# A change to a kernel

A Trainium2 kernel in Tile for eight cores. Each change is traced through the code before it is run; then its result is given, and at the end why.

## The inputs

From the reference program:

~~~python
kernel_name = 'mk_recurrent_d1_jaxref_r2_4894c2'
_drawn_inputs = setup_float32
def setup_float32(seed: int=0):
    np.random.seed(seed)
    _w = jnp.asarray
    def _L0_attn_setup():
        import jax, jax.numpy as jnp
        import numpy as np
        LN_EPS = 1e-05
        key = jax.random.key(0)
        ks = jax.random.split(key, 5)
        B, S, E, H = (4, 512, 512, 16)
        sd = E ** (-0.5)
        return {'x': jax.random.normal(ks[0], (B, S, E), jnp.float32), 'Wq': jax.random.normal(ks[1], (E, E), jnp.float32) * sd, 'Wk': jax.random.normal(ks[2], (E, E), jnp.float32) * sd, 'Wv': jax.random.normal(ks[3], (E, E), jnp.float32) * sd, 'bias_table': jax.random.normal(ks[4], (2 * S - 1, H), jnp.float32) * 0.02, 'ln_gamma': jnp.ones((E,), jnp.float32), 'ln_beta': jnp.zeros((E,), jnp.float32)}
    _L0_attn_in = _L0_attn_setup()
    def _L0_ffn_setup():
        import jax, jax.numpy as jnp
        import numpy as np
        import math
        BETA = 0.9
        THRESHOLD = 1.0
        NUM_STEPS = 5
        ALPHA = 2.0
        @jax.custom_vjp
        def spike_fn(u):
            return (u > 0).astype(u.dtype)
        def _spike_fwd(u):
            return (spike_fn(u), u)
        def _spike_bwd(u, g):
            s = jnp.pi / 2.0 * ALPHA * u
            return (g * (ALPHA / 2.0) / (1.0 + s * s),)
        spike_fn.defvjp(_spike_fwd, _spike_bwd)
        key = jax.random.key(0)
        k1, k2, k3 = jax.random.split(key, 3)
        n_embd = 512
        x = jax.random.normal(k1, (4, 1024, n_embd), dtype=jnp.float32)
        W_fc = jax.random.normal(k2, (4 * n_embd, n_embd), dtype=jnp.float32) / math.sqrt(n_embd)
        W_proj = jax.random.normal(k3, (n_embd, 4 * n_embd), dtype=jnp.float32) / math.sqrt(4 * n_embd)
        return {'x': x, 'W_fc': W_fc, 'W_proj': W_proj}
    _L0_ffn_in = _L0_ffn_setup()
    _d = {'L0_attn_x': _L0_attn_in['x'], 'L0_attn_Wq': _L0_attn_in['Wq'], 'L0_attn_Wk': _L0_attn_in['Wk'], 'L0_attn_Wv': _L0_attn_in['Wv'], 'L0_attn_bias_table': _L0_attn_in['bias_table'], 'L0_attn_ln_gamma': _L0_attn_in['ln_gamma'], 'L0_attn_ln_beta': _L0_attn_in['ln_beta'], 'L0_ffn_W_fc': _L0_ffn_in['W_fc'], 'L0_ffn_W_proj': _L0_ffn_in['W_proj']}
    _x0 = _d['L0_attn_x']
    _d['L0_attn_x'] = jax.random.normal(jax.random.fold_in(jax.random.key(0), 1), (8, 1024, 512), dtype=_x0.dtype)
    del _x0
    return _d
def setup_float32(seed=0):
    import zlib
    import numpy as np
    out = dict(_drawn_inputs(seed))
    spreads = {'L0_attn_ln_gamma': (1.0, 0.2), 'L0_attn_ln_beta': (0.0, 0.1)}
    factors = {'L0_attn_Wq': 6.036, 'L0_attn_Wk': 5.863}
    for name, (base, spread) in spreads.items():
        noise = np.random.default_rng([zlib.crc32(name.encode()), seed]).standard_normal(out[name].shape)
        drawn = base * np.exp(spread * noise) if base else spread * noise
        out[name] = jnp.asarray(drawn.astype(out[name].dtype))
    for name, factor in factors.items():
        out[name] = (out[name] * factor).astype(out[name].dtype)
    return out
def setup_inputs():
    return {k: jnp.asarray(v).astype(jnp.bfloat16) for k, v in setup_float32(0).items()}
~~~

## The kernel

This version passes the check below.

~~~python
import contextlib
from collections import deque
import numpy as np
import concourse.bass as bass
import concourse.tile as tile
from concourse import mybir
from concourse.masks import make_identity
BF = mybir.dt.bfloat16
F32 = mybir.dt.float32
I32 = mybir.dt.int32
U16 = mybir.dt.uint16
AF = mybir.ActivationFunctionType
ALU = mybir.AluOpType
PSUM = bass.MemoryType.PSUM
DRAM = bass.MemoryType.DRAM
S, E, H, D, F = 1024, 512, 16, 32, 2048
NB, EK, FT = 8, 4, 16
SCALE = E ** -0.5
LN_EPS = 1e-5
SHIFT = 4.0
SUM_LO, SUM_HI = 1e-30, 1e30
XW = 1152
TABW = 1280
ENGINES = [getattr(mybir.EngineType, e) for e in ("PE", "DVE", "Activation", "Pool", "SP")]
MESH = ("core_a", "core_b", "hbm")
def input_shard_spec():
    return {
        "L0_attn_x": (MESH, None, None),
        "L0_attn_Wq": (("core_a", "core_b"), "hbm"),
        "L0_attn_Wk": (("core_a", "core_b"), "hbm"),
        "L0_attn_Wv": (("core_a", "core_b"), "hbm"),
        "L0_ffn_W_fc": (MESH, None),
        "L0_ffn_W_proj": (None, MESH),
    }
def _spike_count(y):
    mem = np.float32(0.0)
    count = 0
    for _ in range(5):
        reset = np.float32(1.0) if mem - np.float32(1.0) > 0 else np.float32(0.0)
        mem = np.float32(np.float32(np.float32(0.9) * mem) + y) - reset
        count += int(mem - np.float32(1.0) > 0)
    return count
def _bf16(v):
    bits = np.asarray([v], np.float32).view(np.uint32)
    return ((bits + 0x8000) & 0xFFFF0000).astype(np.uint32).view(np.float32)[0]
def _spike_thresholds():
    found = []
    for k in range(1, 6):
        lo, hi = np.float32(0.0), np.float32(2.0)
        while np.nextafter(lo, hi) < hi:
            mid = np.float32((lo + hi) / np.float32(2.0))
            if _spike_count(mid) >= k:
                hi = mid
            else:
                lo = mid
        found.append(float(lo))
    return found
def kernel(tc, ins, outs):
    nc = tc.nc
    out = outs[0]
    x_in = ins["L0_attn_x"]
    groups = [list(range(8))]
    thresholds = _spike_thresholds()
    rises = []
    levels = [(k / 5.0) / (1.0 + np.exp(-k / 5.0)) for k in range(1, 6)]
    for level in levels:
        rises.append(float(_bf16(level - sum(rises))))
    with contextlib.ExitStack() as stack:
        pool = lambda name, bufs, **kw: stack.enter_context(tc.tile_pool(name=name, bufs=bufs, **kw))
        const = pool("const", 1)
        small = pool("small", 8)
        work = pool("work", 2)
        ppool = pool("p", 26)
        xtoep = pool("xtoep", 2)
        gat = pool("gat", 2)
        dram = pool("dram", 1, space=DRAM)
        sc_pool = pool("sc", 3, space=PSUM)
        misc_pool = pool("misc", 2, space=PSUM)
        def misc(shape, dt=F32):
            return misc_pool.tile(shape, dt, name="misc", tag="misc")
        x_sb = const.tile([128, NB, E], BF, name="x_sb")
        wsh = ppool.tile([128, 3, 256], BF, name="wsh", tag="p")
        for i, nm in enumerate("kqv"):
            nc.scalar.dma_start(out=wsh[:, i, :], in_=ins["L0_attn_W" + nm][:, :])
        for t in range(0, NB, 2):
            nc.sync.dma_start(out=x_sb[:, t:t + 2, :], in_=x_in[0, t * 128:(t + 2) * 128, :].rearrange("(a p) c -> p a c", p=128))
        tab = work.tile([128, 8, H], BF, name="tab", tag="tab", bufs=1)
        rows = 2 * 512 - 1
        nc.sync.dma_start(out=tab[:, 0:7, :], in_=ins["L0_attn_bias_table"][0:896, :].rearrange("(a p) h -> p a h", p=128))
        nc.sync.dma_start(out=tab[0:127, 7, :], in_=ins["L0_attn_bias_table"][896:rows, :])
        fsh = ppool.tile([128, 2, 512], BF, name="fsh", tag="p")
        nc.sync.dma_start(out=fsh[:], in_=ins["L0_ffn_W_fc"][:, :].rearrange("(i p) c -> p i c", p=128))
        psh = ppool.tile([128, 4, 256], BF, name="psh", tag="p")
        nc.sync.dma_start(out=psh[:], in_=ins["L0_ffn_W_proj"][:, :].rearrange("(a p) c -> p a c", p=128))
        gamma = const.tile([128, E], BF, name="gamma")
        beta = const.tile([128, E], BF, name="beta")
        for t, nm in ((gamma, "gamma"), (beta, "beta")):
            nc.sync.dma_start(out=t[:], in_=ins["L0_attn_ln_" + nm][:].unsqueeze(0).broadcast_to([128, E]))
        head = tc.manual_schedule(engines={mybir.EngineType.PE, mybir.EngineType.DVE, mybir.EngineType.Activation})
        head.__enter__()
        ident = const.tile([128, 128], BF, name="ident")
        make_identity(nc, ident[:])
        nexpo = const.tile([128, 1], F32, name="nexpo")
        nc.gpsimd.memset(nexpo[:], -0.5)
        flip = const.tile([128, 128], BF, name="flip")
        negone = const.tile([128, 128], BF, name="negone")
        nc.vector.memset(negone[:], -1.0 / D)
        blk = const.tile([128, 128], BF, name="blk")
        nc.vector.memset(blk[:], 0.0)
        for j in range(4):
            nc.vector.memset(blk[32 * j:32 * j + 32, 32 * j:32 * j + 32], 1.0)
        onecol = const.tile([128, 1], BF, name="onecol")
        nc.vector.memset(onecol[:], 1.0)
        def gather(dst, src):
            with tc.collective(replica_groups=groups, shared_outs=[dst], sems=1) as cc:
                (recv,) = cc.sems
                inc = cc.remote_dma_broadcast_einops(dst, src, remote_sem=recv, repeat="R p f -> S p R f")
                cc.wait_inc(recv, inc, acquire=[dst])
        wq_all = gat.tile([128, 6144], BF, name="wq_all", tag="big")
        wmine = ppool.tile([128, 3, 2, 128], BF, name="wmine", tag="p")
        ps = misc([128, 3, 2, 128], BF)
        for i in range(3):
            for j in range(2):
                nc.tensor.transpose(ps[:, i, j, :], wsh[:, i, j * 128:(j + 1) * 128], ident[:])
            if i == 1:
                nc.scalar.copy(wmine[:, 0:2], ps[:, 0:2])
        nc.scalar.copy(wmine[:, 2], ps[:, 2])
        wkq = wq_all[:, 0:4096].rearrange("p (r f) -> p r f", r=8)
        wv = wq_all[:, 4096:6144].rearrange("p (r f) -> p r f", r=8)
        gather(wkq, wmine[:, 0:2].rearrange("p i j c -> p (i j c)"))
        gather(wv, wmine[:, 2].rearrange("p j c -> p (j c)"))
        kqview = wkq.rearrange("p (a b) (i j c) -> p a b i j c", b=2, i=2, j=2)
        vview = wv.rearrange("p (a b) (j c) -> p a b j c", b=2, j=2)
        def wqkv(nm, g, e):
            return kqview[:, g, e // 2, "kq".index(nm), e % 2, :]
        xnT = const.tile([128, EK, S], BF, name="xnT")
        o_bias = const.tile([128, NB, E], BF, name="o_bias")
        xnR = o_bias[:].rearrange("p (e a) c -> p e (a c)", e=EK)
        def moments(src):
            st = small.tile([128, 6], F32, name="st", tag="st")
            nc.vector.bn_stats(st[:], src)
            return st
        def aggregate(st):
            mv = small.tile([128, 2], F32, name="mv", tag="mv")
            nc.vector.bn_aggr(mv[:], st[:])
            return mv
        def inv_std(mv):
            rstd = small.tile([128, 1], F32, name="rstd", tag="rstd")
            nc.vector.tensor_scalar(rstd[:], mv[:, 1:2], LN_EPS, None, op0=ALU.add)
            nc.gpsimd.tensor_tensor(rstd[:], rstd[:], nexpo[:], op=ALU.pow)
            return rstd
        def norm_in(t, mv, rstd):
            xn = work.tile([128, E], BF, name="xn", tag="xn")
            nc.vector.tensor_scalar(xn[:], x_sb[:, t, :], mv[:, 0:1], rstd[:], op0=ALU.subtract, op1=ALU.mult)
            cols = slice(t * 128, t * 128 + 128)
            ps = sc_pool.tile([128, EK, 128], F32, name="xr", tag="sc")
            for e in range(EK):
                nc.tensor.matmul(ps[:, e, :], xn[:, e * 128:(e + 1) * 128], flip[:], start=e == 0, stop=e == EK - 1)
            nc.scalar.copy(xnR[:, :, cols], ps[:])
            ps = misc([128, EK, 128], BF)
            for e in range(EK):
                nc.tensor.transpose(ps[:, e, :], xn[:, e * 128:(e + 1) * 128], ident[:])
            nc.scalar.copy(xnT[:, :, cols], ps[:])
        st, mvs, rst = {}, {}, {}
        def feed(t):
            if t < NB:
                st[t] = moments(x_sb[:, t, :])
            if t == 0:
                nc.vector.tensor_copy(flip[:], ident[:, ::-1])
            if 0 <= t - 1 < NB:
                mvs[t - 1] = aggregate(st[t - 1])
            if t >= 2:
                norm_in(t - 2, mvs[t - 2], rst[t - 2])
            if 0 <= t - 1 < NB:
                rst[t - 1] = inv_std(mvs[t - 1])
        for t in range(NB):
            feed(t)
        kT = const.tile([128, 4, S], BF, name="kT")
        qT = const.tile([128, 4, S], BF, name="qT")
        kvar = const.tile([128, 4], F32, name="kvar")
        SH = {}
        def proj_k(g):
            ssb = small.tile([128, 2], BF, name="ssb", tag="ssb")
            ss = small.tile([128, 2], F32, name="ss", tag="ss")
            for c in range(2):
                yield 1.05
                ps = misc([128, 512])
                for e in range(EK):
                    nc.tensor.matmul(ps[:], wqkv("k", g, e), xnR[:, e, c * 512:(c + 1) * 512], start=e == 0, stop=e == EK - 1)
                kc = kT[:, g, c * 512:(c + 1) * 512]
                junk = work.tile([128, 512], BF, name="qsq", tag="qsq")
                if g == 0 and c == 1:
                    nc.scalar.activation(junk[:], ps[:], AF.Square, accum_out=ss[:, c:c + 1])
                    nc.vector.tensor_copy(kc, ps[:])
                else:
                    nc.vector.tensor_copy(kc, ps[:])
                    nc.vector.scalar_tensor_tensor(junk[:], kc, 1.0, kc, op0=ALU.mult, op1=ALU.mult, accum_out=ss[:, c:c + 1])
                nc.vector.tensor_copy(ssb[:, c:c + 1], ss[:, c:c + 1])
            yield 0.1
            ps = misc([128, 1])
            for c in range(2):
                nc.tensor.matmul(ps[:], blk[:], ssb[:, c:c + 1], start=c == 0, stop=c == 1)
            nc.vector.tensor_scalar(kvar[:, g:g + 1], ps[:], SHIFT * SHIFT / (D * S), None, op0=ALU.mult)
        def proj_q(g, hf):
            yield 0.0
            yield 1.05
            cols = slice(hf * 512, hf * 512 + 512)
            ps = misc([128, 512])
            for e in range(EK):
                nc.tensor.matmul(ps[:], wqkv("q", g, e), xnT[:, e, cols], start=e == 0, stop=e == EK - 1)
            qsq = work.tile([128, 512], BF, name="qsq", tag="qsq")
            nc.vector.tensor_copy(qT[:, g, cols], ps[:])
            nc.vector.tensor_tensor(qsq[:], qT[:, g, cols], qT[:, g, cols], op=ALU.mult)
            yield 0.27
            ps2 = misc([128, 512])
            nc.tensor.matmul(ps2[:], blk[:], qsq[:], start=True, stop=True)
            sh = work.tile([128, 512], U16, name="shift", tag="shift", bufs=5)
            SH[(g, hf)] = sh[:].bitcast(BF)
            msq = work.tile([128, 512], BF, name="msq", tag="msq", bufs=1)
            nc.vector.tensor_scalar(msq[:], ps2[:], kvar[:, g:g + 1], None, op0=ALU.mult)
            half = work.tile([128, 512], U16, name="half", tag="half", bufs=1)
            nc.vector.tensor_scalar(half[:], msq[:].bitcast(U16), 1, None, op0=ALU.logical_shift_right)
            nc.vector.tensor_scalar(sh[:], half[:], float(0x1FBD), None, op0=ALU.add)
        V1 = const.tile([128, NB, H, 34], BF, name="V1")
        nc.gpsimd.memset(V1[:, :, :, 32:33], 1.0)
        def proj_v(tb):
            yield 1.05
            ps = misc([128, 512])
            for e in range(EK):
                nc.tensor.matmul(ps[:].rearrange("p (a c) -> p a c", a=4), xnR[:, e, tb * 128:(tb + 1) * 128],
                                 vview[:, :, e // 2, e % 2, :], start=e == 0, stop=e == EK - 1)
            nc.vector.tensor_copy(V1[:, tb, :, 0:32], ps[:].rearrange("p (h d) -> p h d", d=32))
        VP = []
        def prefix_v():
            yield 0.0
            Vp = gat.tile([128, NB - 1, E], BF, name="Vp", tag="big")
            VP.append(Vp)
            acc = ppool.tile([128, E], F32, name="vacc", tag="p")
            for i in range(7):
                v = V1[:, i, :, 0:32]
                av = acc[:].rearrange("p (h d) -> p h d", d=32)
                if i == 0:
                    nc.gpsimd.tensor_copy(av, v)
                else:
                    nc.gpsimd.tensor_tensor(av, av, v, op=ALU.add)
                nc.gpsimd.tensor_copy(Vp[:, i, :], acc[:])
        tabd = dram.tile([H, TABW], BF, name="tabd")
        def table():
            yield 0.6
            ps = misc([128, 8, 128], BF)
            for a in range(8):
                n = 128 if a < 7 else 127
                nc.tensor.transpose(ps[0:H, a, 0:n], tab[0:n, a, :], ident[0:n, 0:n])
            tabT = work.tile([H, TABW], BF, name="tabT", tag="tabT", bufs=1)
            flat = ps[0:H].rearrange("p a c -> p (a c)")
            nc.vector.tensor_copy(tabT[:, 0:rows], flat[:, 0:rows])
            nc.vector.tensor_copy(tabT[:, rows:TABW], flat[:, rows - 1:rows].broadcast_to([H, TABW - rows]))
            nc.sync.dma_start(out=tabd[:], in_=tabT[:])
        wfcT = const.tile([128, 8, EK * 256], BF, name="wfcT")
        wpT = const.tile([128, 8, 2 * E], BF, name="wpT")
        def share_fc():
            yield 1.0
            mine = ppool.tile([128, EK, 2, 128], BF, name="fmine", tag="p")
            for i in range(2):
                ps = misc([128, EK, 128], BF)
                for e in range(EK):
                    nc.tensor.transpose(ps[:, e, :], fsh[:, i, e * 128:(e + 1) * 128], ident[:])
                nc.vector.tensor_copy(mine[:, :, i, :], ps[:])
            gather(wfcT[:], mine[:].rearrange("p e i c -> p (e i c)"))
        def share_proj():
            yield 1.0
            mine = ppool.tile([128, 2, 4, 128], BF, name="pmine", tag="p")
            for i in range(2):
                ps = misc([128, 4, 128], BF)
                for a in range(4):
                    nc.tensor.transpose(ps[:, a, :], psh[:, a, i * 128:(i + 1) * 128], ident[:])
                nc.vector.tensor_copy(mine[:, i, :, :], ps[:])
            gather(wpT[:], mine[:].rearrange("p i a c -> p (i a c)"))
        o_sb = const.tile([128, NB, E], BF, name="o_sb")
        started = set()
        CHUNKS = [(0, 4), (4, 2), (6, 1), (7, 1)]
        LAST = NB - 1
        def heads_of(t, pr, sb0, nsb, npr=1):
            return t[:, sb0:sb0 + nsb, pr * 64:(pr + npr) * 64]
        def bias_pair(pr):
            ps = None
            for jj in range(2):
                h = pr * 2 + jj
                xt = xtoep.tile([128, XW], BF, name="xt", tag="xt")
                src = bass.AP(tabd.tensor, tabd.offset + h * TABW, [[1, 128], [1, XW]])
                nc.sync.dma_start(out=xt[:], in_=src)
                yield 0.9
                if jj == 0:
                    ps = misc([128, NB, 2, 32])
                for dd in range(0, -8, -1):
                    nb = NB + dd
                    nc.tensor.matmul(ps[:, 0:nb, jj, :], xt[:, (dd + 7) * 128:(dd + 8) * 128], V1[:, -dd:NB, h, 0:32],
                                     start=dd == 0, stop=False)
                nc.tensor.matmul(ps[:, 1:NB, jj, :], xt[:, 1024:1152], VP[0][:, :, h * 32:h * 32 + 32], start=False, stop=True)
            nc.vector.tensor_copy(o_bias[:, :, pr * 64:pr * 64 + 64], ps[:].rearrange("p s j d -> p s (j d)"))
            started.add(pr)
            for c, (sb0, nsb) in enumerate(CHUNKS):
                if (pr, c) in started:
                    ov = heads_of(o_sb, pr, sb0, nsb)
                    nc.gpsimd.tensor_tensor(ov, ov, heads_of(o_bias, pr, sb0, nsb), op=ALU.add)
        P = {}
        def burst(c, g, b):
            sb0, nsb = CHUNKS[c]
            hf, w, n = sb0 // 4, nsb * 128, 4 // nsb
            off = sb0 * 128 - hf * 512
            pp = [ppool.tile([128, 2, 512], BF, name="p", tag="p") for _ in range(2)]
            sc = [sc_pool.tile([128, 2, 512], F32, name="sc", tag="sc") for _ in range(2)]
            for i in range(n):
                tb = b * n + i
                P[(c, g, tb)] = [(p, i * w) for p in pp]
                for j in range(4):
                    r = slice(32 * j, 32 * j + 32)
                    nc.tensor.matmul(sc[j // 2][:, j % 2, i * w:(i + 1) * w], kT[r, g, tb * 128:(tb + 1) * 128],
                                     qT[r, g, sb0 * 128:sb0 * 128 + w], start=i == 0, stop=False, tile_position=(32 * j, 0))
            for j in range(4):
                r = slice(32 * j, 32 * j + 32)
                nc.tensor.matmul(sc[j // 2][:, j % 2, :].rearrange("p (n w) -> p n w", n=n), negone[r, :],
                                 SH[(g, hf)][r, off:off + w].unsqueeze(1).broadcast_to([32, n, w]),
                                 start=False, stop=True, tile_position=(32 * j, 0))
            for i in range(2):
                nc.scalar.activation(pp[i][:], sc[i][:], AF.Exp, scale=SCALE)
        rsum = const.tile([128, H, NB], F32, name="rsum")
        def pv(c, g, part, parts, late=False):
            sb0, nsb = CHUNKS[c]
            nh = 4 // parts
            h0 = g * 4 + part * nh
            ps = None
            for jj in range(nh):
                if jj * nsb % 4 == 0:
                    yield 0.85
                if ps is None:
                    ps = misc([128, nh, nsb, 33])
                j = part * nh + jj
                for sb in range(nsb):
                    for tb in range(NB):
                        p, o = P[(c, g, tb)][j // 2]
                        nc.tensor.matmul(ps[:, jj, sb, :], p[:, j % 2, o + sb * 128:o + (sb + 1) * 128], V1[:, tb, g * 4 + j, 0:33],
                                         start=tb == 0, stop=tb == NB - 1)
            rs = rsum[:, h0:h0 + nh, sb0:sb0 + nsb]
            nc.vector.tensor_copy(rs, ps[:, :, :, 32])
            rcp = small.tile([128, nh, nsb], F32, name="rcp", tag="rcp")
            nc.vector.reciprocal(rcp[:], rs)
            rb = rcp[:].unsqueeze(3).broadcast_to([128, nh, nsb, 32])
            prs = list(range(h0 // 2, (h0 + nh) // 2))
            ov = heads_of(o_sb, prs[0], sb0, nsb, len(prs)).rearrange("p s (j d) -> p j s d", j=nh)
            if all(pr in started for pr in prs):
                bv = heads_of(o_bias, prs[0], sb0, nsb, len(prs)).rearrange("p s (j d) -> p j s d", j=nh)
                tmp = work.tile([128, nh, nsb, 32], F32, name="tmp", tag="tmp")
                nc.vector.tensor_tensor(tmp[:], ps[:, :, :, 0:32], rb, op=ALU.mult)
                (nc.vector if late else nc.gpsimd).tensor_tensor(ov, bv, tmp[:], op=ALU.add)
            else:
                assert not any(pr in started for pr in prs)
                nc.vector.tensor_tensor(ov, ps[:, :, :, 0:32], rb, op=ALU.mult)
            for pr in prs:
                started.add((pr, c))
            if sb0 == LAST:
                nc.vector.bn_stats(last_st[:, g, :], o_sb[:, LAST, g * 128:g * 128 + 128])
        last_st = const.tile([128, 4, 6], F32, name="last_st")
        hT = {}
        def fc(hf, ft):
            yield 1.05
            if ft % 2 == 0:
                hT[(hf, ft // 2)] = ppool.tile([128, 2, 512], BF, name="hT", tag="p")
            ps = misc([128, 512])
            for e in range(EK):
                nc.tensor.matmul(ps[:], wfcT[:, ft // 2, e * 256 + (ft % 2) * 128:e * 256 + (ft % 2) * 128 + 128],
                                 xnT[:, e, hf * 512:hf * 512 + 512], start=e == 0, stop=e == EK - 1)
            u = work.tile([128, 512], BF, name="u", tag="u")
            dst = hT[(hf, ft // 2)][:, ft % 2, :]
            if hf == 1:
                nc.scalar.activation(u[:], ps[:], AF.Relu)
                nc.vector.tensor_tensor(dst, u[:], u[:], op=ALU.mult)
            else:
                nc.vector.tensor_scalar(u[:], ps[:], 0.0, None, op0=ALU.max)
                nc.gpsimd.tensor_tensor(dst, u[:], u[:], op=ALU.mult)
        G = {}
        def proj(hf, tt):
            ps = None
            for ft in range(FT):
                if ft % 4 == 0:
                    yield 1.05
                if ps is None:
                    ps = misc([128, 512])
                nc.tensor.matmul(ps[:], hT[(hf, ft // 2)][:, ft % 2, tt * 128:(tt + 1) * 128],
                                 wpT[:, ft // 2, (ft % 2) * E:(ft % 2 + 1) * E], start=ft == 0, stop=ft == FT - 1)
            y = ppool.tile([128, 512], F32, name="y", tag="p")
            nc.scalar.copy(y[:], ps[:])
            t = hf * 4 + tt
            gt = work.tile([128, E], BF, name="g", tag="g", bufs=4)
            spikes(y[:], gt[:], 512)
            G[t] = gt
            if t < LAST - 1:
                waiting.append(t)
                finish_waiting()
        def finished(sb):
            gt = G.pop(sb)
            mv = aggregate(moments(o_sb[:, sb, :]))
            rstd = inv_std(mv)
            z = work.tile([128, E], BF, name="z", tag="z")
            fin = gat.tile([128, E], BF, name="fin", tag="fin")
            nc.vector.tensor_scalar(z[:], o_sb[:, sb, :], mv[:, 0:1], rstd[:], op0=ALU.subtract, op1=ALU.mult)
            nc.vector.tensor_tensor(z[:], z[:], gamma[:], op=ALU.mult)
            nc.vector.tensor_tensor(z[:], z[:], beta[:], op=ALU.add)
            nc.vector.tensor_tensor(z[:], z[:], gt[:], op=ALU.mult)
            nc.vector.tensor_tensor(fin[:], z[:], x_sb[:, sb, :], op=ALU.add)
            return fin
        def landing():
            return (spare.pop() if spare else big_tile())[:, 0:8 * E].rearrange("p (r c) -> p r c", r=8)
        def store(sb, every):
            nc.sync.dma_start(out=out[:, sb * 128:(sb + 1) * 128, :].rearrange("r p e -> p r e"), in_=every)
        def finish(sb):
            fin = finished(sb)
            every = landing()
            gather(every, fin[:])
            store(sb, every)
        def spikes(y, gt, n):
            nc.vector.tensor_scalar(gt, y, thresholds[0], float(levels[0]), op0=ALU.is_gt, op1=ALU.mult)
            for k in range(1, 5):
                lv = work.tile([128, 512], BF, name="lv", tag="lv")
                nc.vector.tensor_scalar(lv[:, 0:n], y, thresholds[k], float(levels[k]), op0=ALU.is_gt, op1=ALU.mult)
                nc.vector.tensor_tensor(gt, gt, lv[:, 0:n], op=ALU.max)
        def last_norm(mv, rstd, z):
            nc.vector.tensor_scalar(z[:], o_sb[:, LAST, :], mv[:, 0:1], rstd[:], op0=ALU.subtract, op1=ALU.mult)
            nc.vector.tensor_tensor(z[:], z[:], gamma[:], op=ALU.mult)
            nc.vector.tensor_tensor(z[:], z[:], beta[:], op=ALU.add)
        def last_tiles(prev, c):
            hf, tt = divmod(LAST, 4)
            fin_a = finished(LAST - 1)
            free = wfcT[:].rearrange("p a b -> p (a b)")
            every_a = free[:, 0:8 * E].rearrange("p (r c) -> p r c", r=8)
            every_b = free[:, 8 * E:16 * E].rearrange("p (i r c) -> p i r c", i=2, r=8)
            big = big_tile()
            fin = gat.tile([128, E], BF, name="fin", tag="fin")
            z = work.tile([128, E], BF, name="z", tag="z")
            y = ppool.tile([128, 512], F32, name="y", tag="p")
            cols = [slice(i * 256, i * 256 + 256) for i in range(2)]
            g = {}
            def merge(i):
                t = work.tile([128, 512], BF, name="lv", tag="lv")
                nc.vector.tensor_tensor(t[:, 0:256], z[:, cols[i]], g[i], op=ALU.mult)
                nc.vector.tensor_tensor(fin[:, cols[i]], t[:, 0:256], x_sb[:, LAST, cols[i]], op=ALU.add)
            def proj_half(i):
                ps = misc([128, 256])
                for ft in range(FT):
                    a = (ft % 2) * E + i * 256
                    nc.tensor.matmul(ps[:], hT[(hf, ft // 2)][:, ft % 2, tt * 128:(tt + 1) * 128],
                                     wpT[:, ft // 2, a:a + 256], start=ft == 0, stop=ft == FT - 1)
                nc.scalar.copy(y[:, cols[i]], ps[:])
            def steps(i):
                m = ppool.tile([128, 5, 256], BF, name="steps", tag="steps", bufs=2)
                for k in range(5):
                    nc.vector.tensor_scalar(m[:, k, :], y[:, cols[i]], thresholds[k], rises[k], op0=ALU.is_gt, op1=ALU.mult)
                return m
            def add_steps(i, m):
                ps = sc_pool.tile([128, 256], F32, name="sc", tag="sc")
                for k in range(5):
                    nc.tensor.matmul(ps[:], ident[:], m[:, k, :], start=k == 0, stop=k == 4)
                g[i] = ps[:]
            with tc.collective(replica_groups=groups, shared_outs=[every_a, every_b], sems=3) as cc:
                def send(k, dst, src):
                    return cc.remote_dma_broadcast_einops(dst, src, remote_sem=cc.sems[k], repeat="R p f -> S p R f")
                inc = send(2, every_a, fin_a[:])
                run(pv(*prev, 0, 1, late=True))
                low = check_sums(c)
                proj_half(0)
                flag = read_check(low)
                proj_half(1)
                mv = aggregate(last_st)
                rstd = inv_std(mv)
                m = steps(0)
                add_steps(0, m)
                last_norm(mv, rstd, z)
                bad = load_flag(flag, c)
                with tc.If(bad > 0, preferred_fallthrough_block=True, label=f"sums{c}"):
                    true_max_attention(c, big)
                    mv = aggregate(moments(o_sb[:, LAST, :]))
                    last_norm(mv, inv_std(mv), z)
                m = steps(1)
                add_steps(1, m)
                incs = []
                for i in range(2):
                    merge(i)
                    incs.append(send(i, every_b[:, i], fin[:, cols[i]]))
                cc.wait_inc(cc.sems[2], inc, acquire=[every_a])
                for i in range(2):
                    cc.wait_inc(cc.sems[i], incs[i], acquire=[every_b[:, i]])
            store(LAST - 1, every_a)
            for i in range(2):
                nc.sync.dma_start(out=out[:, LAST * 128:(LAST + 1) * 128, cols[i]].rearrange("r p e -> p r e"), in_=every_b[:, i])
        def check_sums(c):
            sb0, nsb = CHUNKS[c]
            ok = work.tile([128, H, nsb], F32, name="ok", tag="ok", bufs=1)
            rs = rsum[:, :, sb0:sb0 + nsb]
            nc.vector.tensor_scalar(ok[:], rs, SUM_LO, None, op0=ALU.is_ge)
            nc.vector.scalar_tensor_tensor(ok[:], rs, SUM_HI, ok[:], op0=ALU.is_le, op1=ALU.mult)
            low = small.tile([128, 1], BF, name="low", tag="low", bufs=1)
            nc.vector.tensor_reduce(low[:], ok[:], axis=mybir.AxisListType.XY, op=ALU.min)
            return low
        def read_check(low):
            ps = misc([1, 1])
            nc.tensor.matmul(ps[:], low[:], onecol[:], start=True, stop=True)
            flag = small.tile([1, 1], I32, name="flag", tag="flag", bufs=2)
            nc.vector.tensor_scalar(flag[:], ps[:], 127.5, None, op0=ALU.is_lt)
            return flag
        def load_flag(flag, c):
            bad = nc.values_load(flag[0:1, 0:1], min_val=0, max_val=1)
            tc.mark_branch_hint_location(f"sums{c}", bad, engines=ENGINES)
            return bad
        spare = []
        def big_tile():
            return gat.tile([128, 6144], BF, name="big", tag="big")
        def fall_back(bad, c):
            big = big_tile()
            spare.append(big)
            with tc.If(bad > 0, preferred_fallthrough_block=True, label=f"sums{c}"):
                true_max_attention(c, big)
            checked.add(c)
            finish_waiting()
        def true_max_attention(c, slow):
            with tc.For_i(CHUNKS[c][0], sum(CHUNKS[c]), 1) as sb:
                with tc.For_i(0, 4, 1) as g:
                    qs, ks = slow[:, 0:128], slow[:, 128:1152]
                    p, pT = (slow[:, a:a + 1024].rearrange("p (a c) -> p a c", a=2) for a in (1152, 2176))
                    vs = slow[:, 3200:3200 + NB * 4 * 34].rearrange("p (t h d) -> p t h d", t=NB, h=4)
                    on = slow[:, 4288:4416]
                    sc = sc_pool.tile([128, 2, 512], F32, name="sc", tag="sc")
                    aux = sc_pool.tile([128, 1024], F32, name="aux", tag="sc")
                    ps_slow = aux[:, 0:256].bitcast(BF).rearrange("p (i c) -> p i c", i=4)
                    acc = aux[:, 512:545]
                    nc.vector.tensor_copy(qs, qT[:, bass.ds(g, 1), bass.ds(sb * 128, 128)].rearrange("p g c -> p (g c)"))
                    nc.vector.tensor_copy(ks, kT[:, bass.ds(g, 1), :].rearrange("p g c -> p (g c)"))
                    nc.vector.tensor_copy(vs[:, :, :, 0:33], V1[:, :, bass.ds(g * 4, 4), 0:33])
                    for j in range(4):
                        r = slice(32 * j, 32 * j + 32)
                        for i in range(2):
                            nc.tensor.matmul(sc[:, i, :], qs[r, :], ks[r, i * 512:(i + 1) * 512],
                                             start=True, stop=True, tile_position=(32 * j, 0))
                        mx = small.tile([128, 1], F32, name="mx", tag="mx", bufs=1)
                        nc.vector.tensor_reduce(mx[:], sc[:].rearrange("p a c -> p (a c)"), axis=mybir.AxisListType.X, op=ALU.max)
                        nc.vector.tensor_scalar(mx[:], mx[:], -SCALE, None, op0=ALU.mult)
                        nc.scalar.activation(p, sc[:], AF.Exp, scale=SCALE, bias=mx[:])
                        for i in range(2):
                            for k in range(4):
                                nc.tensor.transpose(ps_slow[:, k, :], p[:, i, k * 128:(k + 1) * 128], ident[:])
                            nc.vector.tensor_copy(pT[:, i, :], ps_slow.rearrange("p i c -> p (i c)"))
                        for tb in range(NB):
                            nc.tensor.matmul(acc, pT[:, tb // 4, (tb % 4) * 128:(tb % 4 + 1) * 128], vs[:, tb, j, 0:33],
                                             start=tb == 0, stop=tb == NB - 1)
                        rc = small.tile([128, 1], F32, name="rc", tag="rc", bufs=1)
                        nc.vector.reciprocal(rc[:], acc[:, 32:33])
                        nc.vector.tensor_scalar(on[:, 32 * j:32 * j + 32], acc[:, 0:32], rc[:], None, op0=ALU.mult)
                    sl = (slice(None), bass.ds(sb, 1), bass.ds(g * 128, 128))
                    nc.vector.tensor_tensor(o_sb[sl].rearrange("p s d -> p (s d)"), on, o_bias[sl].rearrange("p s d -> p (s d)"), op=ALU.add)
        def run(gen):
            for _ in gen:
                pass
        waiting = []
        checked = set()
        def chunk_of(sb):
            return next(c for c, (a, n) in enumerate(CHUNKS) if a <= sb < a + n)
        def finish_waiting():
            while waiting and chunk_of(waiting[0]) in checked:
                finish(waiting.pop(0))
        class Filler:
            def __init__(self):
                self.items = deque()
                self.cost = None
                self.gen = None
            def add(self, gen, front=False):
                (self.items.appendleft if front else self.items.append)(gen)
            def spend(self, credit):
                while True:
                    if self.gen is None:
                        if not self.items:
                            return 0.0
                        self.gen = self.items.popleft()
                        self.cost = next(self.gen, None)
                    if self.cost is not None and credit < self.cost * 0.6:
                        return credit
                    if self.cost is not None:
                        credit -= self.cost
                        self.cost = next(self.gen, None)
                    if self.cost is None:
                        self.gen = None
        def weave(*gens):
            live = list(gens)
            pending = [next(g, None) for g in live]
            while any(p is not None for p in pending):
                for i, g in enumerate(live):
                    if pending[i] is not None:
                        yield pending[i]
                        pending[i] = next(g, None)
        def seq(*gens):
            for g in gens:
                yield from g
        def step(gen, n=1):
            for _ in range(n):
                next(gen, None)
        head.__exit__(None, None, None)
        order = tc.manual_schedule(engines={mybir.EngineType.PE})
        order.__enter__()
        k0, q0 = proj_k(0), proj_q(0, 0)
        step(k0)
        step(q0, 2)
        step(k0)
        feed(NB)
        step(q0)
        feed(NB + 1)
        step(k0)
        run(k0)
        run(q0)
        run(proj_v(0))
        run(proj_v(1))
        fill = Filler()
        fill.add(share_fc())
        fill.add(share_proj())
        fill.add(weave(proj_k(1), proj_q(1, 0), seq(*[proj_v(tb) for tb in range(2, 5)])))
        fill.add(weave(proj_k(2), proj_q(2, 0), seq(*[proj_v(tb) for tb in range(5, 8)])))
        fill.add(prefix_v())
        fill.add(table())
        fill.add(weave(proj_k(3), proj_q(3, 0), seq(fc(0, 0), fc(0, 1), fc(0, 2))))
        for g in range(4):
            fill.add(weave(proj_q(g, 1), seq(fc(0, 3 + 2 * g), fc(0, 4 + 2 * g))))
        for pr in range(8):
            fill.add(bias_pair(pr))
            if pr < 5:
                fill.add(fc(0, 11 + pr))
        for tt in range(4):
            fill.add(proj(0, tt))
        for ft in range(FT):
            fill.add(fc(1, ft))
        for tt in range(3):
            fill.add(proj(1, tt))
        credit = 0.0
        prev = None
        pending = None
        for c, (sb0, nsb) in enumerate(CHUNKS):
            for g in range(4):
                attn = iter(())
                for b in range(2 * nsb):
                    burst(c, g, b)
                    if b == 0 and prev is not None:
                        parts = max(1, CHUNKS[prev[0]][1] // 2)
                        attn = seq(*[pv(*prev, i, parts, prev[0] == 3) for i in range(parts)])
                    credit += 2.05
                    for _ in range(2 if b == 0 else 1):
                        cost = next(attn, None)
                        credit -= cost or 0.0
                    slot = 2 * nsb * g + b
                    if pending is not None:
                        if slot == 1:
                            if nsb < 4:
                                run(attn)
                            low = check_sums(pending)
                        if slot == 2:
                            flag = read_check(low)
                        if slot == 3:
                            assert all(pr in started for pr in range(8))
                            fall_back(load_flag(flag, pending), pending)
                            pending = None
                    credit = fill.spend(credit)
                run(attn)
                prev = (c, g)
            pending = c
        fill.spend(1e9)
        order.__exit__(None, None, None)
        tail = tc.manual_schedule(engines={mybir.EngineType.PE, mybir.EngineType.DVE, mybir.EngineType.Pool, mybir.EngineType.Activation})
        tail.__enter__()
        last_tiles(prev, pending)
        tail.__exit__(None, None, None)
~~~

## The check

Each version is built for the chip and then run in the instruction-level simulator with its race detector on. The run must end, and the outputs must be finite and agree with the reference within bounds. A version can fail by a data race, a semaphore race, a deadlock, NaN or inf, wrong values, a read of memory that it has not written, or a refusal by the build. The simulator fills memory that was never written with NaN and refuses most reads of bytes that still belong to an earlier tile. Tile gives a tile its slot at its first write; tiles of one tag take their slots in the order in which the code first writes them, while other ready work may be reordered; a deadlock over slots is found when the kernel is built. The race detector takes semaphore waits and drains, with what follows from them, as order. Queue order serves between TensorE's matmuls and transposes, except in the row-tile case below; on another engine it does not order a compute instruction's write after an earlier compute instruction's read, whatever the distance. It also counts as data races, when nothing orders them, two engines on one PSUM bank and 32-partition quadrant, reads included; two matmuls from different row tiles of one tiling mode into one bank and quadrant; and two Pool instructions in which different Q7 cores both read or both write the same 16 partitions, the cores being counted from each operand's start partition. A wait on an engine's compute instruction covers its earlier compute instructions. Most reads of SBUF or PSUM bytes last written under another tensor's name are refused, padding included.

## Change 1, to the kernel above

~~~diff
--- before.py
+++ after.py
@@ -180,27 +180,26 @@
         kvar = const.tile([128, 4], F32, name="kvar")
         SH = {}
         def proj_k(g):
-            ssb = small.tile([128, 2], BF, name="ssb", tag="ssb")
-            ss = small.tile([128, 2], F32, name="ss", tag="ss")
+            ssb = small.tile([128, 1], BF, name="ssb", tag="ssb")
             for c in range(2):
                 yield 1.05
                 ps = misc([128, 512])
                 for e in range(EK):
                     nc.tensor.matmul(ps[:], wqkv("k", g, e), xnR[:, e, c * 512:(c + 1) * 512], start=e == 0, stop=e == EK - 1)
                 kc = kT[:, g, c * 512:(c + 1) * 512]
-                junk = work.tile([128, 512], BF, name="qsq", tag="qsq")
-                if g == 0 and c == 1:
-                    nc.scalar.activation(junk[:], ps[:], AF.Square, accum_out=ss[:, c:c + 1])
-                    nc.vector.tensor_copy(kc, ps[:])
-                else:
-                    nc.vector.tensor_copy(kc, ps[:])
-                    nc.vector.scalar_tensor_tensor(junk[:], kc, 1.0, kc, op0=ALU.mult, op1=ALU.mult, accum_out=ss[:, c:c + 1])
-                nc.vector.tensor_copy(ssb[:, c:c + 1], ss[:, c:c + 1])
-            yield 0.1
-            ps = misc([128, 1])
-            for c in range(2):
-                nc.tensor.matmul(ps[:], blk[:], ssb[:, c:c + 1], start=c == 0, stop=c == 1)
-            nc.vector.tensor_scalar(kvar[:, g:g + 1], ps[:], SHIFT * SHIFT / (D * S), None, op0=ALU.mult)
+                nc.vector.tensor_copy(kc, ps[:])
+                if c == 0:
+                    junk = work.tile([128, 512], BF, name="qsq", tag="qsq")
+                    ss = small.tile([128, 1], F32, name="ss", tag="ss")
+                    if g == 0:
+                        nc.scalar.activation(junk[:], ps[:], AF.Square, accum_out=ss[:])
+                    else:
+                        nc.vector.scalar_tensor_tensor(junk[:], kc, 1.0, kc, op0=ALU.mult, op1=ALU.mult, accum_out=ss[:])
+                    nc.vector.tensor_copy(ssb[:], ss[:])
+                    yield 0.1
+                    ps = misc([128, 1])
+                    nc.tensor.matmul(ps[:], blk[:], ssb[:], start=True, stop=True)
+                    nc.vector.tensor_scalar(kvar[:, g:g + 1], ps[:], SHIFT * SHIFT / (D * 512), None, op0=ALU.mult)
         def proj_q(g, hf):
             yield 0.0
             yield 1.05
@@ -610,17 +609,17 @@
         step(k0)
         feed(NB)
         step(q0)
+        step(k0)
+        run(q0)
         feed(NB + 1)
-        step(k0)
-        run(k0)
-        run(q0)
-        run(proj_v(0))
-        run(proj_v(1))
         fill = Filler()
+        fill.add(k0)
+        fill.add(proj_v(0))
+        fill.add(proj_v(1))
+        fill.add(weave(proj_k(1), proj_q(1, 0), seq(*[proj_v(tb) for tb in range(2, 5)])))
         fill.add(share_fc())
+        fill.add(weave(proj_k(2), proj_q(2, 0), seq(*[proj_v(tb) for tb in range(5, 8)])))
         fill.add(share_proj())
-        fill.add(weave(proj_k(1), proj_q(1, 0), seq(*[proj_v(tb) for tb in range(2, 5)])))
-        fill.add(weave(proj_k(2), proj_q(2, 0), seq(*[proj_v(tb) for tb in range(5, 8)])))
         fill.add(prefix_v())
         fill.add(table())
         fill.add(weave(proj_k(3), proj_q(3, 0), seq(fc(0, 0), fc(0, 1), fc(0, 2))))
@@ -636,7 +635,7 @@
             fill.add(fc(1, ft))
         for tt in range(3):
             fill.add(proj(1, tt))
-        credit = 0.0
+        credit = 2.0
         prev = None
         pending = None
         for c, (sb0, nsb) in enumerate(CHUNKS):
~~~

### Trace

1. Hunk by hunk.
 - `proj_k`: `ssb` and `ss` shrink to [128,1]. The statistic is taken only at c == 0, with one `blk` matmul into `misc([128, 1])`, and kvar divides by D * 512. Yields become 1.05, 0.1, 1.05. Tags touched: ssb, ss, qsq, misc.
 - Prologue: `step(k0)` and `run(q0)` come before `feed(NB + 1)`; `run(k0)` and `run(proj_v(0))`, `run(proj_v(1))` leave.
 - Filler: k0, proj_v(0), proj_v(1) and weave 1 lead; share_fc, weave 2 and share_proj follow.
 - `credit = 0.0` becomes 2.0.

2. Prologue by hand. The first `step(k0)` stops at 1.05, and `step(q0, 2)` passes 0.0 and stops at 1.05. The next `step(k0)` runs c = 0: four matmuls over xnR columns 0:512, the copy into kT, Square with `accum_out=ss[:]`, the copy into ssb; it stops at 0.1. Is xnR ready? `for t in range(NB): feed(t)` reached norm_in(5), and columns 0:512 need only blocks 0 to 3. `feed(NB)` does norm_in(6). `step(q0)` makes qT columns 0:512 and qsq. The third k0 step runs the blk matmul, writes kvar[:, 0:1], and stops at the c = 1 yield. `run(q0)` then reads `kvar[:, g:g + 1]`, written one step earlier.

3. Does the moved `feed(NB + 1)` still have its inputs? It runs norm_in(7) with rst[7], set by `rst[t - 1] = inv_std(mvs[t - 1])` in feed(8). Block 7 is first needed by k0's c = 1 matmul and proj_v(7), both in the filler, so both come later.

4. Is half of kT missing when bursts begin? Chunk 0 has n = 1, so burst b reads key block tb = b. Bursts 0 to 3 need columns 0:512, already written. Burst 4 needs 512:1024. In slot 0, after burst 0, `fill.spend(4.05)` pops k0; `self.cost = next(self.gen, None)` resumes past the 1.05 yield, runs the whole c = 1 body and returns None. Thus kT's second half is traced free of charge in slot 0, four bursts early.

5. V1 is the sharper deadline. At g = 1, b = 0 `burst(c, g, b)` needs kT, qT and SH for group 1, then two `next(attn, None)` calls run pv's first head over all eight V1 blocks before that slot's spend.
 - Costs: proj_v(0) and proj_v(1) 2.10; weave 1 is 2.20 + 1.32 + 3.15 = 6.67; share_fc 1.00; weave 2 6.67. Sum 16.44.
 - Credit through slot 6: 2.0 + 7 × 2.05 = 16.35. Before proj_v(7) the spend is 15.39, leaving 0.96, and `credit < self.cost * 0.6` compares against 0.63, so proj_v(7) runs in slot 6. Its deadline is after slot 7.
 - Slot 7: −0.09 + 2.05 = 1.96; share_proj leaves 0.96, prefix_v costs 0.0, table leaves 0.36. Weave 3 needs 0.63 and stops.
 The old order ended slot 7 at 16.4 − 15.34 − 0.6 = 0.46, so later placements shift by only 0.10.

6. Could that 0.10 miss a later deadline? Cost from weave 3 to the last bias pair: 6.67 + 4 × 3.42 + 8 × 1.8 + 5 × 1.05 = 40.0, so 58.04 in all. Chunk 0 supplies 67.6 − 10.2 = 57.4. Chunk 1 slots 0 to 2 add 6.15 less at most 2.55, giving 61.0 before `assert all(pr in started for pr in range(8))` at slot 3. Group 3's keys, due at 24 bursts (about 44 credits), are complete near 24.7. The assert holds.

7. Within a weave, does the shift of proj_q(g, 0) precede kvar? Round 1: k runs c = 0, q passes 0.0. Round 2: k's 0.1 resumes and writes kvar; q runs its projection. Round 3: k runs c = 1, then q's 0.27 resumes and reads kvar. Kvar comes one round earlier, and proj_q(g, 1) is later still.

8. Slots. The misc tag has two buffers. PE order in the prologue: k0 c = 0, feed(8) transposes, q0, the statistic, ps2, feed(9) transposes. Each is drained by DVE or ACT work whose inputs come from earlier PE work: the statistic's matmul needs ssb from the first, msq needs kvar from the statistic. No drain needs a later PE instruction. Tag qsq: junk is never read, and q0's qsq is read by the ps2 matmul, so both free. Tag p: at slot 7 there are 16 P tiles plus at most wsh, wmine, fsh, psh, fmine, pmine and vacc: 23 of 26. In group 1 more follow, while part 0 of pv frees eight and the weight tiles are consumed by work already traced. No cycle appears.

9. Races in the new statistic: for g = 0 DVE copies ps while ACT squares the same bank. The Trainium skill says two different engines reading one bank and quadrant collide. Both read one tile, `ps`, on which Tile serializes same-bank pairs of two engines. ss to ssb and ssb to the matmul are ordinary tile dependencies. The [128,1] operands at fp32 and bf16 are legal, and accum_out writes ss before `tensor_copy(ssb[:], ss[:])`.

10. o_bias shares bytes with xnR. Its first bias write is `nc.vector.tensor_copy(o_bias[:, :, pr * 64...` in bias_pair, queued behind weave 3, which holds the last xnR reader, proj_k(3). All accesses are under o_bias's own name.

11. Values. kvar is now 16 × (sum of k² over 32 × 512) / (32 × 512), the same mean square from half the keys. The shift is constant along one query's keys, so it cancels in `rcp` times the numerator. Score deviation is near 9, so the shift is near 35; a change of a percent or two moves exponents by under one, far from SUM_LO and SUM_HI, and check_sums covers the rest. The divisor matches the sample size, so no factor of two enters.

12. Collectives keep the order kq, v, fc, proj, each with its own semaphore. fc(0, 0) still comes after share_fc, and proj(0, 0) after share_proj.

13. Weighing: no fault was found. The riskiest new access is pv's first read of V1[:, 7] at g = 1, b = 0; the 0.96 against 0.63 test in slot 6 puts its write a slot earlier. Next is burst 4's read of kT, closed by k0 resuming in slot 0. What remains is slot order in parts of the scheduler not printed. The forecast is a pass.

Verdict before the run: it passes the check (chance of passing: 90 in 100).

### Result

The version passed the check.

## Why change 1 passed

A near version read memory that it had not written, or went out of bounds:

~~~text
concourse.bass_interp.WorkerFailure: Worker process crashed during simulation: 1 (exit code 1), 2 (exit code 1), 3 (exit code 1), 4 (exit code 1), 5 (exit code 1), 6 (exit code 1), 7 (exit code 1), 8 (exit code 1)
Worker 1 raised RuntimeError: Attempt to read data for sbuf tensor V1_321 (id: 54) accessed memory that's partially uninitialized
(The other workers' errors are in this exception's `raised`, and on stderr.)
~~~

From that version to this one:

~~~diff
--- before.py
+++ after.py
@@ -617,8 +617,8 @@
         fill.add(proj_v(0))
         fill.add(proj_v(1))
+        fill.add(weave(proj_k(1), proj_q(1, 0), seq(*[proj_v(tb) for tb in range(2, 5)])))
         fill.add(share_fc())
+        fill.add(weave(proj_k(2), proj_q(2, 0), seq(*[proj_v(tb) for tb in range(5, 8)])))
         fill.add(share_proj())
-        fill.add(weave(proj_k(1), proj_q(1, 0), seq(*[proj_v(tb) for tb in range(2, 5)])))
-        fill.add(weave(proj_k(2), proj_q(2, 0), seq(*[proj_v(tb) for tb in range(5, 8)])))
         fill.add(prefix_v())
         fill.add(table())
@@ -636,5 +636,5 @@
         for tt in range(3):
             fill.add(proj(1, tt))
-        credit = 0.0
+        credit = 2.0
         prev = None
         pending = None
~~~

The tightest place is the first `pv` of group 0. Its second `next(attn, None)`, in slot 8, reads all eight V1 blocks before that slot's `fill.spend(credit)`, so `proj_v(7)` must be emitted by the spend of slot 7. Nothing here waits for a write that is traced later, and `pv`'s matmul read of unwritten V1 bytes is refused, as the check and the message have it.

- Near version: 2.10 + 1.0 + 1.0 + 6.67 + 5.62 = 16.39 is spent ahead of `proj_v(7)`. Eight slots supply 16.40. The remaining 0.01 is under 1.05 × 0.6 = 0.63, so block 7 has only its ones column from the memset. The message names V1 as partially uninitialized but no block; by this count block 7 is the only one unwritten.
- This version: `share_proj()` moves behind both weaves and `credit = 2.0`. By slot 6, 2.0 + 14.35 − 15.39 = 0.96, which exceeds 0.63, so block 7 is written.

By the same sum either edit alone would emit it in slot 7 (1.01 for the reorder, 2.01 for the credit; not run). The original kernel ran `proj_v(0)` and `proj_v(1)` before the filler, leaving 16.40 − 14.29 = 2.11 in slot 7.

The trace in hindsight. Step 5 decided it: its 15.39 spent, 16.35 supplied, 0.96 against 0.63 and the slot 8 deadline all recount correctly, and the same sum with the near version's order and its `credit = 0.0` reproduces that failure. Step 6's 40.0, 58.04, 57.4 and 61.0 also recount, as do step 8's 23 of 26 tiles. 

The pass settles, for the simulator, step 8's conclusion about slots and that the outputs stay within bounds; it does not measure step 11's percent or two, and the fallback behind `check_sums` could also have covered sums out of range. Step 13 left slot order in unprinted parts of the scheduler open; the build completed, so no slot deadlock was found. The simulator pass settles nothing about the chip.

To carry over. When producers move from a fixed prologue into a credit-driven filler, add up the cost queued ahead of the last producer and compare it, with the start threshold, to the credit available before the first consumer is traced.
